# A change to a kernel

A Trainium2 kernel in raw Bass. Each change is traced through the code before it is run; then its result is given, and at the end why.

## The inputs

From the reference program:

~~~python
kernel_name = 'mk_perceiver_d1_seqx_r8_17d38c'
~~~

The reference program's inputs, by name, type and shape:

~~~text
x: float32 [16, 64, 256]
ctx_1024: float32 [16, 1601, 128]
L0_xattn_Wq: float32 [256, 2048]
L0_xattn_Wk: float32 [128, 2048]
L0_xattn_Wv: float32 [128, 2048]
L0_xattn_Wo: float32 [2048, 256]
L0_xattn_gq: float32 [128]
L0_xattn_gk: float32 [128]
L0_attn_W_qkv: float32 [256, 768]
L0_attn_W_out: float32 [256, 256]
L0_attn_b_out: float32 [256]
L0_ffn_W_gate: float32 [16, 256]
L0_ffn_W_qkv: float32 [768, 256]
~~~

## The kernel

This version passes the check below. Parts that the changes do not touch are left out, as marked.

~~~python
from collections import namedtuple
from contextlib import ExitStack
import concourse.bass as bass
import numpy as np
from concourse import mybir
from concourse.alu_op_type import AluOpType as ALU
F32 = mybir.dt.float32
F32R = mybir.dt.float32r
BF16 = mybir.dt.bfloat16
I32 = mybir.dt.int32
ACT = mybir.ActivationFunctionType
AX = mybir.AxisListType
ABSMAX = bass.bass_isa.ReduceOp.absmax
B, SQ, DIM = 16, 64, 256
SKV, CD = 1601, 128
H, D = 16, 128
INNER = H * D
HS, DS = 16, 16
P = 128
WC = DIM // P
NPAIR = B // 2
# ... lines 22 to 27 left out
BANK = 512
HB = BANK // D
# ... lines 30 to 47 left out
def at(i, per, k):
    return per * i + (CREDIT + k)
# ... lines 50 to 53 left out
def alone(eng, sem):
    eng.sem_inc(sem, 1)
def over(ap, n):
    return ap.unsqueeze(len(ap.shape)).broadcast_to([*ap.shape, n])
def inverse_root_start(nc, dve, sem, x, total, n):
    nc.vector.tensor_scalar(x, total, 1.0 / n, EPS, ALU.mult, ALU.add).then_inc(sem, 1)
def inverse_root_guess(nc, act, S, i, log, y, x):
# ... lines 61 to 63 left out
    nc.scalar.activation(y, log, ACT.Exp, scale=-0.5).then_inc(S.guess, 1)
def inverse_root_end(nc, dve, S, i, y, u, x, out):
    dve.wait_ge(S.guess, at(i, 1, 1))
    nc.vector.scalar_tensor_tensor(u, y, -0.5, y, ALU.mult, ALU.mult).then_inc(S.newton, 1)
    dve.wait_ge(S.newton, at(i, 2, 1))
    nc.vector.tensor_tensor(u, u, x, ALU.mult).then_inc(S.newton, 1)
    dve.wait_ge(S.newton, at(i, 2, 2))
    nc.vector.scalar_tensor_tensor(out, u, 1.5, y, ALU.add, ALU.mult).then_inc(S.root, 1)
# ... lines 72 to 84 left out
def setup(nc, T, psum, dram):
    with ExitStack() as ctx:
# ... lines 87 to 99 left out
        def _(pool):
            nc.gpsimd.memset(T.ident[:, :], 0.0).then_inc(S.consts, 1)
# ... lines 102 to 109 left out
        def _(dve):
            dve.wait_ge(S.consts, 4)
            nc.vector.tensor_copy(T.identb[:, :], T.ident[:, :]).then_inc(S.made, 1)
# ... lines 113 to 117 left out
            nc.vector.tensor_tensor(T.gcol[:, 0:1], g2[:, 0:1], g2[:, 1:2], ALU.mult).then_inc(S.gprod, 1)
            dve.wait_ge(S.gprod, 1)
            nc.vector.tensor_scalar(T.gcol[:, 1:2], T.gcol[:, 0:1], float(SCALE), None, ALU.mult).then_inc(S.made, 1)
            dve.wait_ge(S.gmax, 1)
            nc.vector.tensor_scalar(gmax[:, 1:2], gmax[:, 0:1], -float(np.sqrt(D)), LIMIT, ALU.mult, ALU.add).then_inc(S.made, 1)
# ... lines 123 to 125 left out
def queries(nc, T, psum, dram):
    psT, psK, psS, psO, psM = psum
    with ExitStack() as ctx:
        def sb(name, shape, dt=F32):
            return ctx.enter_context(nc.sbuf_tensor(f"q_{name}", shape, dt))
# ... lines 131 to 134 left out
        xn = sb("xn", [P, WC, P])
# ... lines 136 to 140 left out
        W, S, L, R = primed(nc, ctx, ("wq", "wq0 wq1 wkT wkTh wkTl split passed"), ("query", QUERY_SEMS), ("queryln", ROOT), ("queryrms", ROOT))
# ... lines 142 to 149 left out
        def _(pe):
# ... lines 151 to 159 left out
            with pe.Fori(0, NPAIR) as i:
# ... lines 161 to 166 left out
                for c in range(KC):
                    pe.wait_ge(S.qsquare, at(i, KC, c - 1))
                    cols = slice(c * BANK, (c + 1) * BANK)
# ... lines 170 to 176 left out
                for g in range(KC):
# ... lines 178 to 182 left out
                    last.then_inc(S.qT, 1)
                for g in range(KC):
                    pe.wait_ge(S.qgl, at(i, KC, g + 1))
                    pe.wait_ge(S.qw, at(i, KC, g - 1))
                    for h in range(HB):
                        cols = slice((HB * g + h) * P, (HB * g + h + 1) * P)
# ... lines 189 to 193 left out
        def _(act):
            nc.scalar.preload_act_table_set(LN_EXP)
            for g in range(KC):
                act.wait_ge(W.wkT, g + 1)
                nc.scalar.activation(wkTh[:, HB * g:HB * (g + 1), :], psK[:, g % 2, :].rearrange("p (h c) -> p h c", c=CD),
                                     ACT.Copy).then_inc(W.wkTh, 1)
            with act.Fori(0, NPAIR) as i:
                inverse_root_guess(nc, act, L, i, lx[:, 1, :], lx[:, 2, :], lx[:, 0, :])
                act.wait_ge(S.lnT, at(i, 1, 1))
                nc.scalar.activation(xTh[:, :, :], psT[:, 0:WC * P].rearrange("p (k n) -> p k n", k=WC), ACT.Copy).then_inc(S.lnTh, 1)
                for c in range(KC):
                    cols = slice(c * BANK, (c + 1) * BANK)
                    act.wait_ge(S.qmm, at(i, KC, c + 1))
                    act.wait_ge(S.qT, at(i, KC, c + 1 - KC))
                    nc.scalar.activation(q[:, cols], psK[:, c % 2, :], ACT.Copy).then_inc(S.qcopy, 1)
                    act.wait_ge(S.qsum, at(i, 2, c // 2 - 1))
                    nc.scalar.activation(sq[:, cols], psK[:, c % 2, :], ACT.Square).then_inc(S.qsquare, 1)
                inverse_root_guess(nc, act, R, i, ss[:, 2, :], ss[:, 3, :], ss[:, 1, :])
                for g in range(KC):
                    cols = slice(g * BANK, (g + 1) * BANK)
                    act.wait_ge(S.qT, at(i, KC, g + 1))
                    act.wait_ge(S.qwmm, at(i, KC, g + 1 - KC))
                    nc.scalar.activation(qgh[:, cols], psS[:, g % 2, :], ACT.Copy, scale=T.gcol[:, 1:2]).then_inc(S.qgh, 1)
# ... lines 217 to 224 left out
        def _(dve):
# ... lines 226 to 234 left out
            with dve.Fori(0, NPAIR) as i:
# ... lines 236 to 245 left out
                nc.vector.tensor_scalar(xn[:, :, :].rearrange("p k n -> p (k n)"), x, mv[:, 0:1], lx[:, 4, :],
                                        ALU.subtract, ALU.mult).then_inc(S.centred, 1)
# ... lines 248 to 251 left out
                for k in range(2):
                    dve.wait_ge(S.qsquare, at(i, KC, 2 * k + 2))
                    nc.vector.tensor_reduce(ss[:, 0, 8 * k:8 * k + 8], sq[:, k * 2 * BANK:(k + 1) * 2 * BANK]
                                            .rearrange("p (h d) -> p h d", d=D), AX.X, ALU.add).then_inc(S.qsum, 1)
# ... lines 256 to 259 left out
                for g in range(KC):
                    cols = q[:, g * BANK:(g + 1) * BANK].rearrange("p (h d) -> p h d", d=D)
                    nc.vector.tensor_tensor(cols, cols, over(ss[:, 5, HB * g:HB * (g + 1)], D), ALU.mult).then_inc(S.qn, 1)
                for g in range(KC):
                    cols = slice(g * BANK, (g + 1) * BANK)
                    dve.wait_ge(S.qgh, at(i, KC, g + 1))
                    nc.vector.scalar_tensor_tensor(qgl[:, cols], psS[:, g % 2, :], T.gcol[:, 1:2], qgh[:, cols].bitcast(F32),
                                                   ALU.mult, ALU.subtract).then_inc(S.qgl, 1)
MAIN_SEMS = "ct cth ctl kmm ksq ksum smm zz expd phi pl acc vmm nath nat qh ql oev_a oev_d den rden"
def cross_attention(nc, T, psum, dram):
    psT, psK, psS, psO, psM = psum
    with ExitStack() as ctx:
        def sb(name, shape, dt=F32):
            return ctx.enter_context(nc.sbuf_tensor(f"c_{name}", shape, dt))
# ... lines 274 to 325 left out
        def _(pe):
            def key_chunk(i, k, c):
# ... lines 328 to 331 left out
                cols = slice(c * BANK, (c + 1) * BANK)
# ... lines 333 to 335 left out
            def score_half(i, s, half):
# ... lines 337 to 341 left out
                cols = slice(half * BANK, (half + 1) * BANK)
# ... lines 343 to 345 left out
            def weigh_half(i, v, half):
# ... lines 347 to 353 left out
                cols = slice(half * BANK, (half + 1) * BANK)
# ... lines 355 to 367 left out
            def step(i, v, s, r, k, x):
                if x is not None:
                    if x % NT == 0:
                        pair, b = x // TP, x % TP // NT
                        for k2 in range(2):
                            pe.wait_ge(loaded[b][k2], 16 * i + 16 * (pair + 1))
                    pe.wait_ge(S.ctl, done(i, x - 1, 1))
                    nc.tensor.transpose(psT[:, 0:ROWS], raw[:, x % TP // NT, x % NT, :],
                                        T.ident[0:ROWS, 0:ROWS]).then_inc(S.ct, 1)
                if k is not None:
                    key_chunk(i, k, 0)
                if s is not None:
                    score_half(i, s, 0)
                if k is not None:
                    key_chunk(i, k, 1)
                if s is not None:
                    score_half(i, s, 1)
                if k is not None:
                    key_chunk(i, k, 2)
                if v is not None:
                    weigh_half(i, v, 0)
                if k is not None:
                    key_chunk(i, k, 3)
                if v is not None:
                    weigh_half(i, v, 1)
                if v is not None and v % NT == NT - 1:
                    denominators(i, v // NT)
            pipeline(pe, step)
        @block.scalar
        def _(act):
            nc.scalar.preload_act_table_set(LN_EXP)
            def square(i, k, c):
                act.wait_ge(S.kmm, done(i, k, KC, c + 1))
                act.wait_ge(S.ksum, done(i, k - 2, 2, c // 2 + 1))
                nc.scalar.activation(sq[:, k % 2, c * BANK:(c + 1) * BANK], psK[0:ROWS, c % 2, :], ACT.Square).then_inc(S.ksq, 1)
# ... lines 403 to 405 left out
            def probs_high(i, s):
                act.wait_ge(S.expd, done(i, s, 1))
                act.wait_ge(S.vmm, done(i, s - 2, 1))
                nc.scalar.activation(ph[:, s % 2, :], prob[:, s % 2, :], ACT.Copy).then_inc(S.phi, 1)
            def query_high(i, batch):
# ... lines 411 to 414 left out
                nc.scalar.activation(qwh[:, b, :], src.rearrange("p n h q -> p (n h q)"), ACT.Copy).then_inc(S.qh, 1)
            def context_high(i, batch, piece):
                b = batch % 2
                if piece == 0:
                    for k2 in range(2):
                        act.wait_ge(loaded[b][k2], 16 * i + 16 * (batch // 2 + 1))
                    act.wait_ge(S.vmm, done(i, NT * (batch - 1) - 1, 1))
                nc.scalar.activation(ch[:, b, PIECES[piece], :], raw[:, b, PIECES[piece], :], ACT.Copy).then_inc(S.nath, 1)
            def step(i, v, s, r, k, x):
                e = s - 1 if s is not None and s > 0 else TP - 1 if s is None and v == TP - 2 else None
                if e is not None:
                    exponentials(i, e)
                if k is not None:
                    square(i, k, 0)
                if e is not None:
                    probs_high(i, e)
                if k is not None:
                    square(i, k, 1)
                if x is not None:
                    act.wait_ge(S.ct, done(i, x, 1))
                    act.wait_ge(S.smm, done(i, x - ct_before(x), 2))
                    nc.scalar.activation(cTh[:, CT_SLOT[x % TP], :], psT[:, 0:ROWS], ACT.Copy).then_inc(S.cth, 1)
                if r is not None:
                    n = at(i, TP, r) - CREDIT
                    inverse_root_guess(nc, act, R, n, ss[:, r % 2, 2, :], ss[:, r % 2, 3, :], ss[:, r % 2, 1, :])
                if k is not None:
                    square(i, k, 2)
                    square(i, k, 3)
                    if k % NT == NT - 2 and more(i, k // NT + 1):
                        query_high(i, k // NT + 1)
                    if k % NT - (NT - 6) in range(len(PIECES)) and more(i, k // NT + 1):
                        context_high(i, k // NT + 1, k % NT - (NT - 6))
                if v is not None and v % NT == NT - 1:
                    evacuate(i, v // NT)
            def evacuate(i, batch):
# ... lines 450 to 453 left out
                nc.scalar.activation(dst, psO[:, 0, :], ACT.Copy).then_inc(S.oev_a, 1)
# ... lines 455 to 459 left out
        def _(dve):
# ... lines 461 to 474 left out
            def key_sums(i, k, part):
                dve.wait_ge(S.ksq, done(i, k, KC, 2 * part + 2))
                dve.wait_ge(R.x, done(i, k - 2, 1))
                nc.vector.tensor_reduce(ss[:, k % 2, 0, 8 * part:8 * part + 8],
                                        sq[:, k % 2, part * 2 * BANK:(part + 1) * 2 * BANK].rearrange("p (h d) -> p h d", d=D),
                                        AX.X, ALU.add).then_inc(S.ksum, 1)
            def scale_scores(i, s, half):
                cols = slice(half * BANK, (half + 1) * BANK)
# ... lines 483 to 486 left out
                nc.vector.tensor_tensor(prob[:, s % 2, cols].rearrange("p (h q) -> p h q", q=SQ),
                                        psS[0:ROWS, half, :].rearrange("p (h q) -> p h q", q=SQ),
                                        over(ss[:, s % 2, 5, 8 * half:8 * half + 8], SQ), ALU.mult).then_inc(S.zz, 1)
            def evacuate(i, batch):
                dve.wait_ge(S.vmm, done(i, NT * (batch + 1) - 1, 1))
                nc.vector.tensor_copy(out_half(i, batch, 1), psO[:, 1, :]).then_inc(S.oev_d, 1)
            def step(i, v, s, r, k, x):
                if r is not None:
                    key_sums(i, r, 1)
                    dve.wait_ge(S.ksum, done(i, r, 2))
                    inverse_root_start(nc, dve, R.x, ss[:, r % 2, 1, :], ss[:, r % 2, 0, :], D)
                if s is not None:
                    scale_scores(i, s, 0)
                if k is not None:
                    key_sums(i, k, 0)
                if x is not None:
                    dve.wait_ge(S.cth, done(i, x, 1))
                    dve.wait_ge(S.smm, done(i, x - ct_before(x), 2))
                    nc.vector.tensor_tensor(cTl[:, CT_SLOT[x % TP], :], psT[:, 0:ROWS], cTh[:, CT_SLOT[x % TP], :].bitcast(F32),
                                            ALU.subtract).then_inc(S.ctl, 1)
                if s is not None:
                    scale_scores(i, s, 1)
                if r is not None:
                    n = at(i, TP, r) - CREDIT
                    inverse_root_end(nc, dve, R, n, ss[:, r % 2, 3, :], ss[:, r % 2, 4, :], ss[:, r % 2, 1, :], ss[:, r % 2, 5, :])
                if k is not None:
                    if k % NT == NT - 1 and more(i, k // NT + 1):
                        query_low(i, k // NT + 1)
                    if k % NT - (NT - 5) in range(len(PIECES)) and more(i, k // NT + 1):
                        context_low(i, k // NT + 1, k % NT - (NT - 5))
                if v is not None and v % NT == NT - 1:
                    evacuate(i, v // NT)
                if v is not None and v == TP - 1:
                    dve.wait_ge(S.den, batch_done(i, 1))
                    n = slice(i, i + 1) if isinstance(i, int) else bass.ds(i, 1)
                    nc.vector.reciprocal(T.rden[:, n, :].rearrange("p n h -> p (n h)"), psM[:, 0:H]).then_inc(S.rden, 1)
# ... lines 523 to 527 left out
        def _(pool):
            def step(i, v, s, r, k, x):
                if s is not None and s > 0:
                    low_and_sum(i, s - 1)
                elif s is None and v == TP - 2:
                    low_and_sum(i, TP - 1)
            def low_and_sum(i, s):
# ... lines 535 to 538 left out
                if s % NT == 0:
                    pool.wait_ge(S.den, at(i, 2, batch - 1))
                    nc.gpsimd.tensor_tensor(acc[:, batch % 2, :], prob[:, s % 2, :], T.zero[0:ROWS, :].broadcast_to([ROWS, HQ]), ALU.add).then_inc(S.acc, 1)
                else:
                    pool.wait_ge(S.acc, done(i, s - 1, 1))
                    nc.gpsimd.tensor_tensor(acc[0:rows, batch % 2, :], acc[0:rows, batch % 2, :], prob[0:rows, s % 2, :], ALU.add).then_inc(S.acc, 1)
            pipeline(pool, step)
OUT_SEMS = ("oh ol vmm av avT avh avl wo x2 stats moments centred lnT lnTh lnTl qkvmm qkv_a qkv_b amax")
def project(nc, T, psum, dram):
    psT, psK, psS, psO, psM = psum
    with ExitStack() as ctx:
        def sb(name, shape, dt=F32):
            return ctx.enter_context(nc.sbuf_tensor(f"o_{name}", shape, dt))
# ... lines 552 to 559 left out
        xn = sb("xn", [P, WC, P])
        xTh, xTl = sb("xTh", [P, WC, P], F32R), sb("xTl", [P, WC, P], F32R)
        W, S, L = primed(nc, ctx, ("wo", "wv wo wqkv high low passed"), ("out", OUT_SEMS), ("outln", ROOT))
# ... lines 563 to 576 left out
        def _(pe):
            pe.wait_ge(W.low, len(halves))
            with pe.Fori(0, NPAIR) as i:
                pe.wait_ge(S.ol, at(i, 1, 1))
                for g in range(KC):
                    pe.wait_ge(S.av, at(i, KC, g - 1))
                    for h in range(HB):
                        cols = slice((HB * g + h) * P, (HB * g + h + 1) * P)
# ... lines 585 to 597 left out
                for h in range(H):
                    if h % HB == 0:
                        pe.wait_ge(S.avl, at(i, KC, h // HB + 1))
                    cols = slice(h * P, (h + 1) * P)
# ... lines 602 to 619 left out
        def _(act):
            nc.scalar.preload_act_table_set(LN_EXP)
            for n, (full, high, low, sem) in enumerate(halves):
                act.wait_ge(sem, 16)
                nc.scalar.activation(high, full, ACT.Copy).then_inc(W.high, 1)
            act.wait_ge(W.low, len(halves))
            with act.Fori(0, NPAIR) as i:
# ... lines 627 to 631 left out
                for g in range(KC):
                    cols = slice(g * BANK, (g + 1) * BANK)
                    act.wait_ge(S.avT, at(i, KC, g + 1))
                    act.wait_ge(S.wo, at(i, 1, 0))
                    nc.scalar.activation(avh[:, cols], psS[:, g % 2, :], ACT.Copy).then_inc(S.avh, 1)
# ... lines 637 to 639 left out
                nc.scalar.activation(xTh[:, :, :], psT[:, 0:WC * P].rearrange("p (k n) -> p k n", k=WC), ACT.Copy).then_inc(S.lnTh, 1)
                act.wait_ge(S.qkvmm, at(i, 2, 1))
                nc.scalar.activation(T.qkv[:, bass.ds(i, 1), 0:2 * DIM].rearrange("p n m -> p (n m)"), psO[:, 1, :], ACT.Copy).then_inc(S.qkv_a, 1)
                act.wait_ge(S.qkvmm, at(i, 2, 2))
                nc.scalar.activation(T.qkv[:, bass.ds(i, 1), 2 * DIM:3 * DIM].rearrange("p n m -> p (n m)"), psM[:, 0:DIM], ACT.Copy).then_inc(S.qkv_b, 1)
        @block.vector
        def _(dve):
# ... lines 647 to 649 left out
            with dve.Fori(0, NPAIR) as i:
# ... lines 651 to 655 left out
                for g in range(KC):
                    dve.wait_ge(S.vmm, at(i, KC, g + 1))
                    dve.wait_ge(S.avT, at(i, KC, g + 1 - KC))
                    cols = slice(g * BANK, (g + 1) * BANK)
                    rden = T.rden[:, bass.ds(i, 1), HB * g:HB * (g + 1)].rearrange("p n h -> p (n h)")
                    nc.vector.tensor_tensor(av[:, cols].rearrange("p (h d) -> p h d", d=D),
                                            psK[:, g % 2, :].rearrange("p (h d) -> p h d", d=D), over(rden, D), ALU.mult).then_inc(S.av, 1)
                for g in range(KC):
                    cols = slice(g * BANK, (g + 1) * BANK)
                    dve.wait_ge(S.avh, at(i, KC, g + 1))
                    nc.vector.tensor_tensor(avl[:, cols], psS[:, g % 2, :], avh[:, cols].bitcast(F32), ALU.subtract).then_inc(S.avl, 1)
                x = T.xs[:, bass.ds(i, 1), :].rearrange("p n c -> p (n c)")
                dve.wait_ge(S.wo, at(i, 1, 1))
                nc.vector.tensor_tensor(x, x, psO[:, 0, 0:DIM], ALU.add).then_inc(S.x2, 1)
# ... lines 670 to 679 left out
                nc.vector.tensor_scalar(xn[:, :, :].rearrange("p k n -> p (k n)"), x, mv[:, 0:1], lx[:, 4, :],
                                        ALU.subtract, ALU.mult).then_inc(S.centred, 1)
# ... lines 682 to 689 left out
                nc.vector.tensor_reduce(amax[:, 2:3], psM[:, 0:DIM], AX.X, ALU.max, apply_absolute_value=True).then_inc(S.amax, 1)
HH = P // DS
NC = HS // HH
VB = 2 * DS + 2
SM_SEMS = "smm smax sub exp inv pT pTe vbd pv"
ATT_SEMS = "u expo magic sum q8 T qT kbd dup o oT oTe proj x3"
FFN_SEMS = ("stats moments centred lnT lnTe mm gmax eq cand first ind gsub gexp gsum gtop q kw ks vw vs vtop krep T "
            "qT kbd dup y")
def scores_pe(nc, pe, S, scores, qT, kbd, start=True):
    for b in range(2):
        for c in range(NC):
            last = nc.tensor.matmul(scores[b * SQ:(b + 1) * SQ, c, :], qT[:, c, b * SQ:(b + 1) * SQ], kbd(c, b),
                                    start=start, stop=True)
    last.then_inc(S.smm, 1)
def transpose_pe(nc, pe, T, S, i, out, prob):
    pe.wait_ge(S.exp, at(i, 1, 1))
    for c in range(NC):
        for m in range(HS // 4):
            last = nc.tensor.transpose(out[:, c, m * P:(m + 1) * P], prob[:, (4 * c + m) * P:(4 * c + m + 1) * P], T.ident[:, :])
        last.then_inc(S.pT, 1)
def weigh_pe(nc, pe, S, i, out, pT, vbd):
    pe.wait_ge(S.vbd, at(i, 1, 1))
    for m in range(HS // 2):
        if m % 4 == 0:
            pe.wait_ge(S.pTe, at(i, NC, m // 4 + 1))
        for b in range(2):
            last = nc.tensor.matmul(out[b * SQ:(b + 1) * SQ, m * VB:(m + 1) * VB],
                                    pT[:, m, b * SQ:(b + 1) * SQ], vbd(b, m), start=True, stop=True)
    last.then_inc(S.pv, 1)
def transposed_act(nc, act, S, i, dst, src):
    for c in range(NC):
        act.wait_ge(S.pT, at(i, NC, c + 1))
        nc.scalar.activation(dst[:, 4 * c:4 * c + 4, :].rearrange("p m n -> p (m n)"), src[:, c, :], ACT.Copy).then_inc(S.pTe, 1)
def softmax_dve(nc, dve, S, i, scores, shifted, st):
    dve.wait_ge(S.smm, at(i, 1, 1))
    nc.vector.tensor_reduce(st[:, 0, :], scores.rearrange("p (h k) -> p h k", k=SQ), AX.X, ALU.max).then_inc(S.smax, 1)
    dve.wait_ge(S.smax, at(i, 1, 1))
    dve.wait_ge(S.pT, at(i, NC, 0))
    nc.vector.tensor_tensor(shifted.rearrange("p (h k) -> p h k", k=SQ), scores.rearrange("p (h k) -> p h k", k=SQ),
                            over(st[:, 0, :], SQ), ALU.subtract).then_inc(S.sub, 1)
def values_and_inverse_dve(nc, dve, S, i, pv, st):
    pv = pv.rearrange("p (m j) -> p m j", j=VB)
    dve.wait_ge(S.pv, at(i, 1, 1))
    nc.vector.reciprocal(st[:, 1, :].rearrange("p (m h) -> p m h", h=2), pv[:, :, 2 * DS:VB]).then_inc(S.inv, 1)
    dve.wait_ge(S.inv, at(i, 1, 1))
    return pv[:, :, 0:2 * DS].rearrange("p m (h d) -> p m h d", d=DS), over(st[:, 1, :].rearrange("p (m h) -> p m h", h=2), DS)
def self_attentions(nc, T, psum, dram):
    psT, psK, psS, psO, psM = psum
    with ExitStack() as ctx:
        def sb(name, shape, dt=F32):
            return ctx.enter_context(nc.sbuf_tensor(f"s_{name}", shape, dt))
        wout, bout = sb("wout", [P, WC, DIM]), sb("bout", [P, DIM])
        wgate, wgT = sb("wgate", [HS, DIM]), sb("wgT", [P, WC, HS])
        wqkv, wT = sb("wqkv", [P, 3 * WC, DIM]), sb("wT", [P, WC, 3 * DIM])
        am, sc = sb("am", [P, 3]), sb("sc", [P, 4, 3])
        mask8, mask2 = sb("mask8", [P, HH]), sb("mask2", [P, 2])
        sel, selb = sb("sel", [P, 2, 2, SQ]), sb("selb", [P, 2, 2, SQ], BF16)
        maskc, maskb = sb("maskc", [SQ, SQ]), sb("maskb", [SQ, SQ], BF16)
        iota_i, iota = sb("iota_i", [P, HS], I32), sb("iota", [P, HS])
        u, e, r8 = sb("u", [P, 3 * DIM]), sb("e", [P, 3 * DIM]), sb("r8", [P, 3 * DIM], BF16)
        q8T, k8bd = sb("q8T", [P, NC, P], BF16), sb("k8bd", [P, NC, 2, HH, SQ], BF16)
        prob, pT = sb("prob", [P, HS * SQ]), sb("pT", [P, HS // 2, P])
        prob2, pT2 = sb("prob2", [P, HS * SQ]), sb("pT2", [P, HS // 2, P])
        vbd, vbd2 = sb("vbd", [P, 2, HS // 2, VB]), sb("vbd2", [P, 2, VB])
        st, st2, o, oT = sb("st", [P, 2, HS]), sb("st2", [P, 2, HS]), sb("o", [P, DIM]), sb("oT", [P, WC, P])
        stats, mv, lx = sb("stats", [P, 6]), sb("mv", [P, 2]), sb("lx", [P, 5, 1])
        xn, xT = sb("xn", [P, WC, P]), sb("xT", [P, WC, P])
        gt, gs = sb("gt", [P, 5, HS]), sb("gs", [P, 4])
        q2, q2T = sb("q2", [P, DIM]), sb("q2T", [P, NC, P])
        kw, vw, ks = sb("kw", [P, DIM]), sb("vw", [P, DIM]), sb("ks", [P, 3, DS])
        krep, k2bd = sb("krep", [P, HH, DS]), sb("k2bd", [P, 2, HH, SQ])
        y = sb("y", [P, DIM])
        W, A, AS, G, GS, L = primed(nc, ctx, ("ws", "wout bout wgate wqkv gT gTe wT wTe m8 m2 sel causal maskb iota iotaf xb selb am amall sc stored passed"),
                                    ("att", ATT_SEMS), ("attsm", SM_SEMS), ("ffn", FFN_SEMS), ("ffnsm", SM_SEMS), ("ffnln", ROOT))
# ... lines 764 to 780 stand in the diff
            sp.dma_start(wgate[:, :], dram["L0_ffn_W_gate"]).then_inc(W.wgate, 16)
            sp.dma_start(wout[:, :, :], dram["L0_attn_W_out"].rearrange("(k p) n -> p k n", p=P)).then_inc(W.wout, 16)
            sp.dma_start(bout[:, :], dram["L0_attn_b_out"].rearrange("(a n) -> a n", a=1).broadcast_to([P, DIM])).then_inc(W.bout, 16)
            out = dram["out"].rearrange("b q c -> (b q) c").rearrange("(n p) c -> n p c", p=P)
            with sp.Fori(0, NPAIR) as i:
                sp.wait_ge(G.y, at(i, 2, 2))
                sp.dma_start(out[bass.ds(i, 1), :, :].rearrange("n p c -> (n p) c"), y[:, :]).then_inc(stored, 16)
                sp.wait_ge(stored, 16 * i + 16)
                alone(sp, W.passed)
        @block.gpsimd
        def _(pool):
            for m, width, sem in ((mask8, DS, W.m8), (mask2, SQ, W.m2)):
# ... lines 793 to 802 left out
            nc.gpsimd.affine_select(out=sel[:, :, :, :], in_=sel[:, :, :, :], compare_op=ALU.not_equal, fill=1.0, base=0,
                                    pattern=[[-SQ, 2], [0, 2], [-1, SQ]], channel_multiplier=1).then_inc(W.sel, 1)
            nc.gpsimd.memset(maskc[:, :], 0.0).then_inc(W.causal, 1)
            pool.wait_ge(W.causal, 1)
            nc.gpsimd.affine_select(out=maskc[:, :], in_=maskc[:, :], compare_op=ALU.is_ge, fill=-FAR, base=0,
                                    pattern=[[-1, SQ]], channel_multiplier=1).then_inc(W.causal, 1)
            pool.wait_ge(W.bout, 16)
            nc.gpsimd.tensor_tensor(T.xs[:, :, :], T.xs[:, :, :], bout[:, :].unsqueeze(1).broadcast_to([P, NPAIR, DIM]), ALU.add).then_inc(W.xb, 1)
            nc.gpsimd.iota(iota_i[:, :], pattern=[[1, HS]], base=-HS, channel_multiplier=0).then_inc(W.iota, 1)
            pool.wait_ge(W.am, 1)
            nc.gpsimd.partition_all_reduce(sc[:, 0, :], am[:, :], P, ABSMAX).then_inc(W.amall, 1)
        @block.tensor
        def _(pe):
            pe.wait_ge(W.wgate, 16)
            for k in range(WC):
                last = nc.tensor.transpose(psT[:, k * HS:(k + 1) * HS], wgate[:, k * P:(k + 1) * P], T.ident[0:HS, 0:HS])
            last.then_inc(W.gT, 1)
            pe.wait_ge(W.wqkv, 16)
            for k in range(WC):
                for f in range(3 * WC):
                    bank, n = (psK, psS)[k], f
                    last = nc.tensor.transpose(bank[:, n // 4, n % 4 * P:(n % 4 + 1) * P], wqkv[:, f, k * P:(k + 1) * P], T.ident[:, :])
                last.then_inc(W.wT, 1)
            pe.wait_ge(W.gTe, 1)
            pe.wait_ge(W.wTe, 2 * WC)
# ... lines 828 to 839 stand in the diff
                if a is not None:
                    pe.wait_ge(A.q8, at(a, 1, 1))
                    for n in range(2 * NC):
                        last = nc.tensor.transpose(bf[:, n * P:(n + 1) * P], r8[:, n * P:(n + 1) * P], T.identb[:, :])
                    last.then_inc(A.T, 1)
                    pe.wait_ge(A.x3, at(a, 1, 0))
                    for b in range(2):
                        last = nc.tensor.matmul(psM[:, b * DIM:(b + 1) * DIM], selb[:, b, :, :].rearrange("p c k -> p (c k)"),
# ... lines 848 to 865 stand in the diff
                        last = nc.tensor.matmul(ffn_dup[:, b * DS:(b + 1) * DS], sel[:, b, :, :].rearrange("p c k -> p (c k)"),
                                                ks[:, 2, :], start=True, stop=True)
                    last.then_inc(G.dup, 1)
                    for b in range(2):
                        for c in range(NC):
                            nc.tensor.matmul(ffn_scores[b * SQ:(b + 1) * SQ, c, :], T.identb[0:SQ, 0:SQ],
                                             maskb[:, :].unsqueeze(1).broadcast_to([SQ, HH, SQ]), start=True, stop=False)
                if a is not None:
                    transpose_pe(nc, pe, T, AS, a, att_scores, prob)
                if f is not None:
                    pe.wait_ge(G.qT, at(f, 1, 1))
                    pe.wait_ge(G.kbd, at(f, 1, 1))
                    scores_pe(nc, pe, GS, ffn_scores, q2T, lambda c, b: k2bd[:, b, :, :].rearrange("p h k -> p (h k)"), False)
                if a is not None:
                    pe.wait_ge(GS.vbd, at(a, 1, 0))
                    weigh_pe(nc, pe, AS, a, att_pv, pT, lambda b, m: vbd[:, b, m, :])
                    pe.wait_ge(A.o, at(a, 1, 1))
                    for k in range(WC):
                        last = nc.tensor.transpose(psT[:, k * P:(k + 1) * P], o[:, k * P:(k + 1) * P], T.ident[:, :])
                    last.then_inc(A.oT, 1)
                    pe.wait_ge(A.oTe, at(a, 1, 1))
# ... lines 887 to 895 stand in the diff
                last.then_inc(G.mm, 1)
            pipeline(pe, step)
        @block.scalar
        def _(act):
            act.wait_ge(W.gT, 1)
            nc.scalar.activation(wgT[:, :, :], psT[:, 0:WC * HS].rearrange("p (k h) -> p k h", k=WC), ACT.Copy).then_inc(W.gTe, 1)
            for k in range(WC):
                act.wait_ge(W.wT, k + 1)
                bank = (psK, psS)[k]
                nc.scalar.activation(wT[:, k, 0:BANK], bank[:, 0, :], ACT.Copy).then_inc(W.wTe, 1)
# ... lines 906 to 912 stand in the diff
                    for g in range(3):
# ... lines 914 to 923 stand in the diff
                if f is not None:
                    act.wait_ge(G.gsub, at(f, 1, 1))
                    nc.scalar.activation(gt[:, 4, :], gt[:, 3, :], ACT.Exp).then_inc(G.gexp, 1)
# ... lines 927 to 933 stand in the diff
                    transposed_act(nc, act, AS, a, pT, att_scores)
                    act.wait_ge(A.oT, at(a, 1, 1))
                    nc.scalar.activation(oT[:, :, :].rearrange("p k n -> p (k n)"), psT[:, 0:DIM], ACT.Copy).then_inc(A.oTe, 1)
# ... lines 937 to 943 stand in the diff
            nc.vector.tensor_reduce(am[:, :], T.amax[:, :, :].rearrange("p n g -> p g n"), AX.X, ALU.max).then_inc(W.am, 1)
            dve.wait_ge(W.sel, 2)
            nc.vector.tensor_copy(selb[:, :, :, :], sel[:, :, :, :]).then_inc(W.selb, 1)
            dve.wait_ge(W.iota, 1)
            nc.vector.tensor_copy(iota[:, :], iota_i[:, :]).then_inc(W.iotaf, 1)
            dve.wait_ge(W.amall, 1)
            nc.vector.tensor_scalar(sc[:, 1, :], sc[:, 0, :], 1.0 / FP8_MAX, None, ALU.mult).then_inc(W.sc, 1)
            dve.wait_ge(W.sc, 1)
            nc.vector.reciprocal(sc[:, 2, :], sc[:, 1, :]).then_inc(W.sc, 1)
            nc.vector.tensor_tensor(sc[:, 3, 1:2], sc[:, 1, 0:1], sc[:, 1, 1:2], ALU.mult).then_inc(W.sc, 1)
            dve.wait_ge(W.sc, 3)
            nc.vector.tensor_scalar(sc[:, 3, 0:1], sc[:, 3, 1:2], float(1.0 / np.sqrt(DS)), None, ALU.mult).then_inc(W.sc, 1)
            dve.wait_ge(W.sc, 4)
            nc.vector.tensor_copy(sc[:, 3, 2:3], sc[:, 1, 2:3]).then_inc(W.sc, 1)
            dve.wait_ge(W.m8, 3)
            dve.wait_ge(W.m2, 3)
            dve.wait_ge(W.causal, 2)
            nc.vector.tensor_copy(maskb[:, :], maskc[:, :]).then_inc(W.maskb, 1)
            for b in range(2):
                nc.vector.tensor_copy(vbd2[:, b, 2 * DS:VB], mask2[:, :])
                nc.vector.tensor_copy(vbd[:, b, :, 2 * DS:VB], mask2[:, :].unsqueeze(1).broadcast_to([P, HS // 2, 2]))
# ... lines 965 to 971 stand in the diff
                    dve.wait_ge(A.u, at(a, 1, 1))
                    nc.vector.tensor_scalar(e[:, :].bitcast(I32), u[:, :].bitcast(I32), 0x7F800000, None, ALU.bitwise_and).then_inc(A.expo, 1)
                if f is not None:
                    dve.wait_ge(G.stats, at(f, 1, 1))
                    alone(dve, W.passed)
                    nc.vector.bn_aggr(mv[:, :], stats[:, :]).then_inc(G.moments, 1)
                if a is not None:
                    dve.wait_ge(A.expo, at(a, 1, 1))
                    nc.vector.tensor_scalar(e[:, :], e[:, :], 2.0 ** -6, 1.5 * 2.0 ** 20, ALU.max, ALU.mult).then_inc(A.magic, 1)
# ... lines 981 to 983 left out
                if a is not None:
                    dve.wait_ge(A.magic, at(a, 1, 1))
                    nc.vector.tensor_tensor(u[:, :], u[:, :], e[:, :], ALU.add).then_inc(A.sum, 1)
                if f is not None:
                    inverse_root_end(nc, dve, L, f, lx[:, 2, :], lx[:, 3, :], lx[:, 0, :], lx[:, 4, :])
                    dve.wait_ge(L.root, at(f, 1, 1))
                    nc.vector.tensor_scalar(xn[:, :, :].rearrange("p k n -> p (k n)"), latents(f), mv[:, 0:1], lx[:, 4, :],
                                            ALU.subtract, ALU.mult).then_inc(G.centred, 1)
# ... lines 992 to 996 left out
                if a is not None:
                    dve.wait_ge(A.qT, at(a, 1, 1))
                    for c in range(NC):
                        k8 = bf[:, (NC + c) * P:(NC + c + 1) * P].rearrange("p (b k) -> p b k", b=2).unsqueeze(2).broadcast_to([P, 2, HH, SQ])
                        m8 = mask8[:, :].unsqueeze(1).unsqueeze(3).broadcast_to([P, 2, HH, SQ])
                        nc.vector.tensor_tensor(k8bd[:, c, :, :, :], k8, m8, ALU.mult).then_inc(A.kbd, 1)
                    dve.wait_ge(A.dup, at(a, 1, 1))
                    for b in range(2):
                        last = nc.vector.tensor_tensor(vbd[:, b, :, 0:2 * DS].rearrange("p m (h d) -> p m h d", d=DS),
                                                       psM[:, b * DIM:(b + 1) * DIM].rearrange("p (m h d) -> p m h d", h=2, d=DS),
                                                       mask2[:, :].unsqueeze(1).unsqueeze(3).broadcast_to([P, HS // 2, 2, DS]), ALU.mult)
                    last.then_inc(AS.vbd, 1)
                if f is not None:
                    selected(f)
                if a is not None:
# ... lines 1012 to 1019 stand in the diff
                                            mask2[:, :].unsqueeze(1).unsqueeze(3).broadcast_to([P, 2, 2, DS]), ALU.mult).then_inc(GS.vbd, 1)
                if a is not None:
                    pv, inv = values_and_inverse_dve(nc, dve, AS, a, att_pv, st)
                    nc.vector.scalar_tensor_tensor(o[:, :].rearrange("p (m h d) -> p m h d", h=2, d=DS), pv, sc[:, 1, 2:3], inv,
                                                   ALU.mult, ALU.mult).then_inc(A.o, 1)
                if f is not None:
                    softmax_dve(nc, dve, GS, f, ffn_scores.rearrange("p a n -> p (a n)"), prob2[:, :], st2)
# ... lines 1027 to 1038 stand in the diff
                dve.wait_ge(G.mm, at(f, 3, 1))
                nc.vector.tensor_reduce(gs[:, 0:1], ffn_gate, AX.X, ALU.max).then_inc(G.gmax, 1)
                dve.wait_ge(G.gmax, at(f, 1, 1))
                nc.vector.tensor_scalar(gt[:, 3, :], ffn_gate, gs[:, 0:1], None, ALU.subtract).then_inc(G.gsub, 1)
                nc.vector.tensor_scalar(gt[:, 0, :], ffn_gate, gs[:, 0:1], None, ALU.is_ge).then_inc(G.eq, 1)
                dve.wait_ge(G.eq, at(f, 1, 1))
                nc.vector.tensor_tensor(gt[:, 1, :], gt[:, 0, :], iota[:, :], ALU.mult).then_inc(G.cand, 1)
                dve.wait_ge(G.cand, at(f, 1, 1))
                nc.vector.tensor_reduce(gs[:, 1:2], gt[:, 1, :], AX.X, ALU.min).then_inc(G.first, 1)
# ... lines 1048 to 1050 left out
                nc.vector.tensor_reduce(gs[:, 2:3], gt[:, 4, :], AX.X, ALU.add).then_inc(G.gsum, 1)
                dve.wait_ge(G.gsum, at(f, 1, 1))
                nc.vector.reciprocal(gs[:, 3:4], gs[:, 2:3]).then_inc(G.gtop, 1)
            def selected(f):
                dve.wait_ge(G.ind, at(f, 1, 1))
                dve.wait_ge(G.q, at(f, 1, 1))
                nc.vector.tensor_tensor(kw[:, :].rearrange("p (h d) -> p h d", d=DS), psK[:, 0, DIM:2 * DIM].rearrange("p (h d) -> p h d", d=DS),
                                        over(gt[:, 2, :], DS), ALU.mult).then_inc(G.kw, 1)
                dve.wait_ge(G.mm, at(f, 3, 3))
                nc.vector.tensor_tensor(vw[:, :].rearrange("p (h d) -> p h d", d=DS), psK[:, 1, 0:DIM].rearrange("p (h d) -> p h d", d=DS),
                                        over(gt[:, 2, :], DS), ALU.mult).then_inc(G.vw, 1)
                dve.wait_ge(G.kw, at(f, 1, 1))
                nc.vector.tensor_reduce(ks[:, 0, :], kw[:, :].rearrange("p (h d) -> p d h", d=DS), AX.X, ALU.add).then_inc(G.ks, 1)
                dve.wait_ge(G.vw, at(f, 1, 1))
                nc.vector.tensor_reduce(ks[:, 1, :], vw[:, :].rearrange("p (h d) -> p d h", d=DS), AX.X, ALU.add).then_inc(G.vs, 1)
                dve.wait_ge(G.ks, at(f, 1, 1))
                nc.vector.tensor_copy(krep[:, :, :], ks[:, 0, :].unsqueeze(1).broadcast_to([P, HH, DS])).then_inc(G.krep, 1)
                dve.wait_ge(G.gtop, at(f, 1, 1))
                dve.wait_ge(G.vs, at(f, 1, 1))
                nc.vector.tensor_scalar(ks[:, 2, :], ks[:, 1, :], gs[:, 3:4], None, ALU.mult).then_inc(G.vtop, 1)
            pipeline(dve, step)
def build(nc, dram):
    with ExitStack() as ctx:
        def sb(name, shape, dt=F32):
            return ctx.enter_context(nc.sbuf_tensor(name, shape, dt))
        def pb(name, banks):
            return ctx.enter_context(nc.psum_tensor(name, [P, banks, BANK] if banks > 1 else [P, BANK], F32))
        psum = pb("psT", 1), pb("psK", 2), pb("psS", 2), pb("psO", 2), pb("psM", 1)
        T = Shared()
        T.ident, T.identb = sb("ident", [P, P]), sb("identb", [P, P], BF16)
        T.ones, T.zero, T.shift, T.gcol = sb("ones", [P, 1]), sb("zero", [P, 1]), sb("shift", [P, 1]), sb("gcol", [P, 2])
        T.xs, T.rden, T.amax = sb("xs", [P, NPAIR, DIM]), sb("rden", [P, NPAIR, H]), sb("amax", [P, NPAIR, 3])
        with ExitStack() as crossing:
            T.big = crossing.enter_context(nc.sbuf_tensor("big", [P, NPAIR * 2 * HQ], F32))
            T.queries = T.big[:, :].rearrange("p (n b h q) -> p n b h q", n=NPAIR, b=2, q=SQ)
# ... lines 1086 to 1091 left out
            T.qkv = crossing.enter_context(nc.sbuf_tensor("qkv", [P, NPAIR, 3 * DIM], F32))
# ... lines 1093 to 1109 left out
~~~

## The check

Each version is built for the chip and then run in the instruction-level simulator with its race detector on. The run must end, and the outputs must be finite and agree with the reference within bounds. A version can fail by a data race, a semaphore race, a deadlock, NaN or inf, wrong values, a read of memory that it has not written, or a refusal by the build. The simulator fills memory that was never written with NaN and refuses most reads of bytes that still belong to an earlier tile.

## Change 1, to the kernel above

~~~diff
--- before.py
+++ after.py
@@ -764,17 +764,19 @@
         stored = W.stored
         bf = psT[:, :].bitcast(BF16)
         att_scores, att_pv, att_proj = psS[:, :, :], psO[:, 0, 0:HS // 2 * VB], psM[:, 0:DIM]
-        ffn_scores, ffn_pv, ffn_small = psK[:, :, :], psO[:, 1, 0:HS // 2 * VB], psO[:, 1, :]
-        ffn_gate, ffn_dup = ffn_small[:, BANK - HS:BANK], psO[:, 0, BANK - 2 * DS:BANK]
+        ffn_scores, ffn_pv = psK[:, :, :], psO[:, 1, 0:HS // 2 * VB]
+        ffn_lnT, ffn_gate, ffn_T, ffn_dup = psS[:, 0, 0:DIM], psS[:, 1, 0:HS], psT[:, 0:(NC + 1) * P], psO[:, 0, BANK - 2 * DS:BANK]
         block = ctx.enter_context(nc.Block())
         def latents(i):
             n = slice(i, i + 1) if isinstance(i, int) else bass.ds(i, 1)
             return T.xs[:, n, :].rearrange("p n c -> p (n c)")
         def pipeline(eng, step):
-            step(0, None)
-            with eng.Fori(0, NPAIR - 1) as i:
-                step(i + 1, i)
-            step(None, NPAIR - 1)
+            step(0, None, None)
+            step(1, 0, None)
+            with eng.Fori(0, NPAIR - 2) as i:
+                step(i + 2, i + 1, i)
+            step(None, NPAIR - 1, NPAIR - 2)
+            step(None, None, NPAIR - 1)
         @block.sync
         def _(sp):
             sp.dma_start(wqkv[:, :, :], dram["L0_ffn_W_qkv"].rearrange("(k p) n -> p k n", p=P)).then_inc(W.wqkv, 16)
@@ -828,12 +830,14 @@
             pe.wait_ge(W.wout, 16)
             pe.wait_ge(W.selb, 1)
             pe.wait_ge(W.maskb, 1)
-            def step(a, f):
+            def step(a, f, g):
+                if g is not None:
+                    transpose_pe(nc, pe, T, GS, g, ffn_scores, prob2)
                 if f is not None:
                     pe.wait_ge(G.centred, at(f, 1, 1))
-                    pe.wait_ge(G.y, at(f, 2, -1))
+                    pe.wait_ge(AS.pTe, at(f, NC, NC))
                     for k in range(WC):
-                        last = nc.tensor.transpose(ffn_small[:, k * P:(k + 1) * P], xn[:, k, :], T.ident[:, :])
+                        last = nc.tensor.transpose(ffn_lnT[:, k * P:(k + 1) * P], xn[:, k, :], T.ident[:, :])
                     last.then_inc(G.lnT, 1)
                     pe.wait_ge(G.lnTe, at(f, 1, 1))
                     product(ffn_gate, lambda k: wgT[:, k, :])
@@ -848,18 +852,25 @@
                                                 r8[:, 2 * DIM:3 * DIM], start=True, stop=True)
                     last.then_inc(A.dup, 1)
                 if f is not None:
+                    if g is not None:
+                        pe.wait_ge(GS.pTe, at(g, NC, NC))
                     product(psK[:, 0, :], lambda k: wT[:, k, 0:2 * DIM])
                     product(psK[:, 1, 0:DIM], lambda k: wT[:, k, 2 * DIM:3 * DIM])
-                if a is not None:
+                if g is not None:
+                    pe.wait_ge(G.y, at(g, 2, -1))
+                    weigh_pe(nc, pe, GS, g, ffn_pv, pT2, lambda b, m: vbd2[:, b, :])
+                if a is not None:
+                    if f is not None:
+                        pe.wait_ge(G.gtop, at(f, 1, 1))
                     pe.wait_ge(A.qT, at(a, 1, 1))
                     pe.wait_ge(A.kbd, at(a, NC, NC))
                     scores_pe(nc, pe, AS, att_scores, q8T, lambda c, b: k8bd[:, c, b, :, :].rearrange("p h k -> p (h k)"))
                 if f is not None:
                     pe.wait_ge(G.krep, at(f, 1, 1))
-                    nc.tensor.transpose(ffn_small[:, NC * P:(NC + 1) * P], krep[:, :, :].rearrange("p h d -> p (h d)"), T.ident[:, :])
+                    nc.tensor.transpose(ffn_T[:, NC * P:(NC + 1) * P], krep[:, :, :].rearrange("p h d -> p (h d)"), T.ident[:, :])
                     pe.wait_ge(G.q, at(f, 1, 1))
                     for n in range(NC):
-                        last = nc.tensor.transpose(ffn_small[:, n * P:(n + 1) * P], q2[:, n * P:(n + 1) * P], T.ident[:, :])
+                        last = nc.tensor.transpose(ffn_T[:, n * P:(n + 1) * P], q2[:, n * P:(n + 1) * P], T.ident[:, :])
                     last.then_inc(G.T, 1)
                     pe.wait_ge(G.vtop, at(f, 1, 1))
                     for b in range(2):
@@ -887,9 +898,6 @@
                     for k in range(WC):
                         last = nc.tensor.matmul(att_proj, oT[:, k, :], wout[:, k, :], start=(k == 0), stop=(k == WC - 1))
                     last.then_inc(A.proj, 1)
-                if f is not None:
-                    transpose_pe(nc, pe, T, GS, f, ffn_scores, prob2)
-                    weigh_pe(nc, pe, GS, f, ffn_pv, pT2, lambda b, m: vbd2[:, b, :])
             def product(out, w):
                 for k in range(WC):
                     last = nc.tensor.matmul(out, xT[:, k, :], w(k), start=(k == 0), stop=(k == WC - 1))
@@ -906,7 +914,7 @@
                 nc.scalar.activation(wT[:, k, BANK:3 * DIM], bank[:, 1, 0:3 * DIM - BANK], ACT.Copy).then_inc(W.wTe, 1)
             nc.scalar.preload_act_table_set(LN_EXP)
             act.wait_ge(W.sc, 5)
-            def step(a, f):
+            def step(a, f, g):
                 if a is not None:
                     act.wait_ge(A.q8, at(a, 1, 0))
                     n = slice(a, a + 1) if isinstance(a, int) else bass.ds(a, 1)
@@ -914,10 +922,12 @@
                         cols = slice(g * DIM, (g + 1) * DIM)
                         last = nc.scalar.activation(u[:, cols], T.qkv[:, n, cols].rearrange("p n m -> p (n m)"), ACT.Copy, scale=sc[:, 2, g:g + 1])
                     last.then_inc(A.u, 1)
+                if g is not None:
+                    transposed_act(nc, act, GS, g, pT2, ffn_scores)
                 if f is not None:
                     inverse_root_guess(nc, act, L, f, lx[:, 1, :], lx[:, 2, :], lx[:, 0, :])
                     act.wait_ge(G.lnT, at(f, 1, 1))
-                    nc.scalar.activation(xT[:, :, :].rearrange("p k n -> p (k n)"), ffn_small[:, 0:DIM], ACT.Copy).then_inc(G.lnTe, 1)
+                    nc.scalar.activation(xT[:, :, :].rearrange("p k n -> p (k n)"), ffn_lnT, ACT.Copy).then_inc(G.lnTe, 1)
                 if a is not None:
                     act.wait_ge(A.T, at(a, 1, 1))
                     nc.scalar.activation(q8T[:, :, :].rearrange("p c n -> p (c n)"), bf[:, 0:NC * P], ACT.Copy).then_inc(A.qT, 1)
@@ -927,7 +937,7 @@
                     act.wait_ge(G.mm, at(f, 3, 2))
                     nc.scalar.activation(q2[:, :], psK[:, 0, 0:DIM], ACT.Copy).then_inc(G.q, 1)
                     act.wait_ge(G.T, at(f, 1, 1))
-                    nc.scalar.activation(q2T[:, :, :].rearrange("p k n -> p (k n)"), ffn_small[:, 0:DIM], ACT.Copy).then_inc(G.qT, 1)
+                    nc.scalar.activation(q2T[:, :, :].rearrange("p k n -> p (k n)"), ffn_T[:, 0:DIM], ACT.Copy).then_inc(G.qT, 1)
                 if a is not None:
                     act.wait_ge(AS.sub, at(a, 1, 1))
                     nc.scalar.activation(prob[:, :], prob[:, :], ACT.Exp, scale=sc[:, 3, 0:1]).then_inc(AS.exp, 1)
@@ -937,7 +947,6 @@
                 if f is not None:
                     act.wait_ge(GS.sub, at(f, 1, 1))
                     nc.scalar.activation(prob2[:, :], prob2[:, :], ACT.Exp, scale=1.0 / np.sqrt(DS)).then_inc(GS.exp, 1)
-                    transposed_act(nc, act, GS, f, pT2, ffn_scores)
             pipeline(act, step)
         @block.vector
         def _(dve):
@@ -965,7 +974,7 @@
             dve.wait_ge(W.iotaf, 1)
             dve.wait_ge(W.xb, 1)
             dve.wait_ge(W.sc, 5)
-            def step(a, f):
+            def step(a, f, g):
                 if f is not None:
                     nc.vector.bn_stats(stats[:, :], latents(f)).then_inc(G.stats, 1)
                 if a is not None:
@@ -1012,8 +1021,15 @@
                     softmax_dve(nc, dve, AS, a, att_scores.rearrange("p a n -> p (a n)"), prob[:, :], st)
                 if f is not None:
                     dve.wait_ge(G.qT, at(f, 1, 1))
-                    k2 = ffn_small[:, NC * P:(NC + 1) * P].rearrange("p (b k) -> p b k", b=2).unsqueeze(2).broadcast_to([P, 2, HH, SQ])
+                    k2 = ffn_T[:, NC * P:(NC + 1) * P].rearrange("p (b k) -> p b k", b=2).unsqueeze(2).broadcast_to([P, 2, HH, SQ])
                     nc.vector.tensor_tensor(k2bd[:, :, :, :], k2, mask8[:, :].unsqueeze(1).unsqueeze(3).broadcast_to([P, 2, HH, SQ]), ALU.mult).then_inc(G.kbd, 1)
+                if g is not None:
+                    pv, inv = values_and_inverse_dve(nc, dve, GS, g, ffn_pv, st2)
+                    dve.wait_ge(stored, 16 * g)
+                    nc.vector.tensor_tensor(y[:, :].rearrange("p (m h d) -> p m h d", h=2, d=DS), pv, inv, ALU.mult).then_inc(G.y, 1)
+                    dve.wait_ge(G.y, at(g, 2, 1))
+                    nc.vector.tensor_tensor(y[:, :], y[:, :], latents(g), ALU.add).then_inc(G.y, 1)
+                if f is not None:
                     dve.wait_ge(G.dup, at(f, 1, 1))
                     nc.vector.tensor_tensor(vbd2[:, :, 0:2 * DS].rearrange("p b (h d) -> p b h d", d=DS),
                                             ffn_dup.rearrange("p (b d) -> p b d", b=2).unsqueeze(2).broadcast_to([P, 2, 2, DS]),
@@ -1027,12 +1043,6 @@
                 if a is not None:
                     dve.wait_ge(A.proj, at(a, 1, 1))
                     nc.vector.tensor_tensor(latents(a), att_proj, latents(a), ALU.add).then_inc(A.x3, 1)
-                if f is not None:
-                    pv, inv = values_and_inverse_dve(nc, dve, GS, f, ffn_pv, st2)
-                    dve.wait_ge(stored, 16 * f)
-                    nc.vector.tensor_tensor(y[:, :].rearrange("p (m h d) -> p m h d", h=2, d=DS), pv, inv, ALU.mult).then_inc(G.y, 1)
-                    dve.wait_ge(G.y, at(f, 2, 1))
-                    nc.vector.tensor_tensor(y[:, :], y[:, :], latents(f), ALU.add).then_inc(G.y, 1)
                 if a is not None:
                     dve.wait_ge(A.x3, at(a, 1, 1))
             def select_head(f):
~~~

### Trace

1. Inventory of the diff, hunk by hunk.
 - 764: the FFN's PSUM views move. `ffn_lnT` becomes psS bank 0, `ffn_gate` psS bank 1, `ffn_T` psT columns 0 to 383. `ffn_pv` and `ffn_dup` stay in psO. `pipeline` now calls `step` with three arguments: (0,None,None), (1,0,None), a loop of 6 trips, and two drain steps.
 - 828: the PE step takes `g`, does `transpose_pe` for `g` first, and waits `AS.pTe` before the layer-norm transposes.
 - 848: waits on `GS.pTe`, `G.y` and `G.gtop` are added. `weigh_pe` for `g` moves up. The transposes of `krep` and `q2` go to psT.
 - 887: the old transpose and weigh for `f` are removed.
 - 906, 914, 927, 937: the ACT step takes `g`, `transposed_act` for `g` comes after the `u` activations, sources are renamed, and the old call at the end is removed.
 - 965, 1012, 1027: the DVE step takes `g`. The two `y` instructions move to before the `vbd2` write and use `latents(g)`.

2. Parameters of `pipeline`. NPAIR is 8. `a` takes 0, 1, then i+2 for i = 0..5, so 0..7. `f` takes 0, then i+1 = 1..6, then 7. `g` takes 0..5, then 6, then 7. Every index is covered once. HH is 128/16 = 8, so NC = 2.

3. PSUM views. Does `ffn_lnT` in psS bank 0 overwrite something live? psS holds `att_scores`, and later its transposes, which ACT reads in `transposed_act(nc, act, AS, a, pT, att_scores)`. The new `pe.wait_ge(AS.pTe, at(f, NC, NC))` is met only after both of ACT's copies for that pair. It closes there, since `f` was `a` one step earlier.

4. `ffn_gate` in psS bank 1 is read by DVE for `gmax`, `gsub` and `eq`. The next writer of the bank is `scores_pe` for `a`, behind `pe.wait_ge(G.gtop, at(f, 1, 1))`. `gtop` follows `gsum`, later in program order than the gate's readers. On DVE, whose queue the Trainium skill calls strict FIFO, those readers precede it, and `gsum` sums `gt[:, 4, :]`, which depends on `gsub` through ACT's Exp. `eq` is issued right after `gsub`, and is waited on by the chain's `G.eq`.

5. `ffn_T` in psT. The bytes held `bf`, read by ACT (`q8T`) and DVE (`k8bd`). PE passes `A.qT` and `A.kbd` in the same step before the `krep` transpose. psT is next written by the `o` transposes, after `G.qT` and `G.kbd`, which follow the reads of `ffn_T`. No open access remains.

6. The ACT step, line by line. The signature is `def step(a, f, g):`. The first block is `if a is not None:`, and inside it the unchanged printed line `for g in range(3):` runs `cols = slice(g * DIM, (g + 1) * DIM)`. Next comes, still in the same function, `if g is not None: transposed_act(nc, act, GS, g, pT2, ffn_scores)`. Question: which `g` does that test see?

7. In Python a `for` target is an ordinary local of the function, and a parameter of the same name is the same local. The loop leaves `g` = 2. So in every step with `a` not None the test is true and the call receives the constant 2, not the parameter. In step(0, None, None) the parameter was None, which was meant to skip the call.

8. Step 0 by hand on ACT. `A.q8` at(0,1,0) is the credit and passes. Three activations write `u`, and `A.u` is incremented. Then `transposed_act` with i = 2, c = 0: `act.wait_ge(S.pT, at(i, NC, c + 1))` asks for 2*2 + CREDIT + 1 = CREDIT + 5 on `GS.pT`. The sets are made by `primed`, whose body is left out. The convention of `at` puts the count before any work at CREDIT: at(0, per, 0) must pass, and at(0, per, 1) must wait for the first increment.

9. Who increments `GS.pT`? Only `last.then_inc(S.pT, 1)` in `transpose_pe`, called with GS in the PE step under `if g is not None`. PE's step contains no printed loop over `g`, so its first such call is in the first trip of the Fori, with g = 0. Reaching CREDIT + 5 takes two increments per pair for g = 0 and 1 and one more for g = 2.

10. Can PE get there while ACT stands? PE step 0: it waits `A.q8`, which DVE can give from `u`. It transposes r8 into `bf`, raises `A.T`, passes `A.x3` on credit, does the `dup` matmuls, then meets `pe.wait_ge(A.qT, at(a, 1, 1))` with a = 0. `A.qT` is raised by ACT's `q8T` copy, which comes after the stuck call on ACT's queue. ACT's queue is strict FIFO, so it cannot pass the wait.

11. DVE in step 0: it waits `A.qT` at(0,1,1) before writing `k8bd`. It stands there too. The sync queue waits `G.y`, which needs DVE. PE waits on ACT, ACT on PE: a closed cycle, on every schedule.

12. Could the build refuse the Python instead? The integer 2 is a legal index for `at`, and the copy's views (`pT2`, `ffn_scores`) are legal for ACT reading PSUM and writing SBUF. In the Fori body `g` is also 2, likewise legal. Only the two drain steps, with `a` None, see the intended `g`.

13. Does some race come before the cycle? In step 0 the PE and DVE work for `a` = 0 is unchanged, and ACT's extra instruction never starts. Nothing new touches memory.

14. Remaining places. The `products` into psK for `f` sit behind `GS.pTe` at(g, NC, NC). `weigh_pe` into psO bank 1 is behind `G.y` at(g, 2, -1), the previous pair's first `y` instruction, the one that reads `ffn_pv`. `vbd2` for `f` is written after DVE's wait on `GS.pv` for `g`. `prob2` for `f` waits `GS.pT` at(f, NC, 0). These would be ordered if ACT's `g` were the intended one.

15. Weighing. One fault is certain and is met in the first step: the loop variable `g` in ACT's step overwrites the parameter, so ACT waits for `GS.pT` of pair 2 before it has done pair 0's `q8T`. The forecast is a deadlock, found by the build or by the simulator stopping.

Verdict before the run: it deadlocks (chance of passing: 2 in 100).

### Result

The version deadlocked.

~~~text
DeadlockException: Deadlock detected!
simulate(): machine quiescent with 22 timeline(s) still parked — deadlock:
  core 0 I-7673: parked on SemWait { wait: SyncWait { sync_type: semaphore, id: 231, ant_name: Some("att_qT"), wait_mode: sem_ge_imm, wait_value: Some(65), wait_reg: None }, receive_overhead_ns: 12 }
  core 0 I-8041: parked on SemWait { wait: SyncWait { sync_type: semaphore, id: 124, ant_name: Some("ffnsm_pT"), wait_mode: sem_ge_imm, wait_value: Some(69), wait_reg: None }, receive_overhead_ns: 8 }
  core 0 I-8219: parked on SemWait { wait: SyncWait { sync_type: semaphore, id: 231, ant_name: Some("att_qT"), wait_mode: sem_ge_imm, wait_value: Some(65), wait_reg: None }, receive_overhead_ns: 7 }
[cut]
~~~

## Trying a fix

Steps 7 to 11 find this fault. With CREDIT 64, the `ffnsm_pT` wait for 69 in I-8041 is step 8's CREDIT + 5; the two `att_qT` waits for 65 are steps 10 and 11. Only ACT's `for g in range(3):` needs another name; the message is cut.

~~~diff
--- before.py
+++ after.py
@@ -919,7 +919,7 @@
                     act.wait_ge(A.q8, at(a, 1, 0))
                     n = slice(a, a + 1) if isinstance(a, int) else bass.ds(a, 1)
-                    for g in range(3):
-                        cols = slice(g * DIM, (g + 1) * DIM)
-                        last = nc.scalar.activation(u[:, cols], T.qkv[:, n, cols].rearrange("p n m -> p (n m)"), ACT.Copy, scale=sc[:, 2, g:g + 1])
+                    for part in range(3):
+                        cols = slice(part * DIM, (part + 1) * DIM)
+                        last = nc.scalar.activation(u[:, cols], T.qkv[:, n, cols].rearrange("p n m -> p (n m)"), ACT.Copy, scale=sc[:, 2, part:part + 1])
                     last.then_inc(A.u, 1)
                 if g is not None:
~~~

With the loop named `part`, the parameter `g` survives: ACT skips `transposed_act` in the first two steps and then serves pairs 0 to 7 once each. The waits of PE, ACT and DVE then appear acyclic, and the moved PSUM views have their readers waited for. No tile or semaphore is added. The remaining risk is a fault hidden by the early stop, or a second loop over `g` in DVE's left-out lines. Chance of passing: 88 in 100.

The patched version passed the check.

The run confirms that the renamed target cures the deadlock, and that the build accepts it and the outputs agree in the simulator; the patched version was not run on a chip. It gives up nothing of change 1 and adds no wait. The pass does not test the new waits or moved PSUM views one by one. The forecast's remark on a second loop over `g` in DVE's left-out lines was a guess, and the run met no such fault.

## Why change 1 failed

The rule is Python's scoping: a `for` target rebinds a parameter of the same name, and a later test in the function sees the last loop value. Before change 1, ScalarE's `step(a, f)` had no parameter `g`, and nothing after the loop read that name. A chip would likely hang too: the Trainium skill's page on debugging hangs lists unsatisfiable semaphore waits as a cause. Not run on one.

The trace in hindsight. The forecast of a deadlock was right. Step 7 decided it, with the loop leaving `g` = 2, and steps 8 to 10 closed the cycle between TensorE and ScalarE; these hold.

Step 8 rested on the left-out body of `primed` and on a reading of `at`; the parked values bear that reading out. Step 15 left open whether the build or the simulator would stop; the message comes from `simulate()`, so the kernel was built. The failing run could not test the orderings that step 14 argues for; the patched version keeps them, and its run met no failure there.

To carry over. When a change adds a parameter to a step function, look through the unchanged lines of that function for a loop target of the same name that rebinds it before the new guard, and work out the wait value that the rebound number gives.
